# A change to a kernel

A Trainium2 kernel in raw Bass. Each change is traced through the code before it is run; then its result is given, and at the end why.

## The inputs

From the reference program:

~~~python
kernel_name = 'mk_sandwich_d1_jaxref_r4_856e08'
~~~

The reference program's inputs, by name, type and shape:

~~~text
L0_attn_hidden_states: float32 [4, 1024, 512]
L0_attn_W_in: float32 [512, 2048]
L0_attn_b_in: float32 [2048]
L0_attn_conv_w: float32 [4, 1024]
L0_attn_conv_b: float32 [1024]
L0_attn_W_x: float32 [1024, 160]
L0_attn_W_dt: float32 [128, 1024]
L0_attn_b_dt: float32 [1024]
L0_attn_W_out: float32 [1024, 512]
L0_attn_b_out: float32 [512]
L0_attn_a_log: float32 [1024, 16]
L0_attn_d_param: float32 [1024]
L0_ffn_SU_ug: float32 [512]
L0_ffn_SU_dp: float32 [2048]
L0_ffn_Wscale_ug: float32 [4096]
L0_ffn_Wscale_dp: float32 [512]
L0_ffn_W_up: float32 [2048, 512]
L0_ffn_W_gate: float32 [2048, 512]
L0_ffn_W_down: float32 [512, 2048]
~~~

## The kernel

This version passes the check below. Parts that the changes do not touch are left out, as marked.

~~~python
import concourse.bass as bass
from concourse import mybir
from contextlib import ExitStack
F32 = mybir.dt.float32
F32R = mybir.dt.float32r
ALU = mybir.AluOpType
ACT = mybir.ActivationFunctionType
P = 128
DM, DI, NST, DTR, KC = 512, 1024, 16, 128, 4
FF = 2048
BATCH, SEQ = 4, 1024
TOK = BATCH * SEQ
EPS = 1e-5
BIG = 3.0e38
T = 256
TB = T // P
NCH = TOK // T
CPB = SEQ // T
KT = DM // P
DT = DI // P
HALO = KC - 1
def wait_first(eng, sem, value, passed):
    eng.wait_ge(sem, value)
    eng.sem_inc(passed, 1)
def mamba_block(nc, x, W, scratch_bc, x2):
    ctx = ExitStack()
    with ctx:
        def sb(name, shape, dt=F32):
            return ctx.enter_context(nc.sbuf_tensor(name, shape, dt))
        def pb(name, shape):
            return ctx.enter_context(nc.psum_tensor(name, shape, F32))
        def sem(name):
            return ctx.enter_context(nc.semaphore(name))
        w_in = sb("w_in", [P, KT, 2 * DI])
        w_x = sb("w_x", [P, DT, DTR + 2 * NST])
        w_dt = sb("w_dt", [P, DI])
# ... lines 37 to 39 left out
        ident = sb("ident", [P, P])
# ... lines 41 to 46 left out
        a_neg = sb("a_neg", [P, DT, NST])
        lim = sb("lim", [P, NCH + 1, 2])
        lim_now = sb("lim_now", [P, 2])
# ... lines 50 to 60 left out
        xnT = [sb(f"xnT{i}", [P, KT, T]) for i in range(2)]
        hid = sb("hid", [P, DT, HALO + T])
        soft_e = hid[:, :, 0:T]
        soft_w = sb("soft_w", [P, DT, T])
        conv = [sb(f"conv{i}", [P, DT, T]) for i in range(2)]
        delta = [sb(f"delta{i}", [P, DT, T]) for i in range(2)]
        gate = sb("gate", [P, DT, T])
        u = sb("u", [P, DT, T])
        dtin = soft_w[:, 0, :]
        bc = soft_w[0:TB * 2 * NST, 1, 0:P]
        bcT = [sb(f"bcT{i}", [P, P // (2 * NST), 2 * NST]) for i in range(2)]
        NBG = 2
        NG = NST // NBG
# ... lines 74 to 91 stand in the diff
        bb_in = [sem("bb_in0"), sem("bb_in1")]
        e_done = sem("e_done"); w_done = sem("w_done"); q_done = sem("q_done"); ln_done = sem("ln_done")
        lq_done = sem("lq_done"); delta_done = sem("delta_done"); u_done = sem("u_done")
        da_done = sem("da_done"); da0_raw = sem("da0_raw"); da0_done = sem("da0_done"); inject_done = sem("inject_done"); prod_done = sem("prod_done"); dbx_done = sem("dbx_done"); half_done = sem("half_done"); scan_done = sem("scan_done")
        carry_done = sem("carry_done"); h_turned = sem("h_turned"); acc_done = sem("acc_done")
        y_turned = sem("y_turned"); y_skip = sem("y_skip"); y_gated = sem("y_gated"); out_mm = sem("out_mm")
        st2_done = sem("st2_done"); mv2_done = sem("mv2_done"); veps2_done = sem("veps2_done")
        rstd2_done = sem("rstd2_done"); shift2_done = sem("shift2_done"); res_done = sem("res_done")
        z_done = sem("z_done")
        NLOAD, NLATE = 8, 6
        sp_passed, pe_passed, dve_passed, pool_passed = (sem(f"{e}_passed") for e in ("sp", "pe", "dve", "pool"))
        FRONT_UNITS = ["xT"] * KT + ["hid"] * DT + ["conv"] * DT + ["dtin", "bcT"] + ["bc"] * TB + ["dt"] * DT
        U_FRONT, U_ALL = len(FRONT_UNITS), len(FRONT_UNITS) + DT
        assert U_FRONT % 4 == 0 and U_ALL % 4 == 0
        O_XT, O_HID, O_CONV = 0, KT, KT + DT
        O_DTIN = O_CONV + DT
        O_BCT = O_DTIN + 1
# ... lines 109 to 111 left out
        def unit(c, i):
            if isinstance(c, int) and c < 0:
                return i
            return c * U_ALL + (U_FRONT + i)
        def gate_unit(c, i, has_front):
            return unit(c, i + (O_GATE if has_front else 0))
# ... lines 118 to 131 left out
        def schedule(iteration, front0, epilogue):
# ... lines 133 to 137 left out
            return pair, lambda: (iteration(NCH - 1, (NCH - 1) % 2, True, False), epilogue())
        def run(eng, iteration, front0, epilogue):
            pair, finish = schedule(iteration, front0, epilogue)
            with eng.Fori(0, (NCH - 2) // 2) as p:
# ... lines 142 to 144 left out
        def _(sp):
            sp.dma_start(xb[:, :, :], x[0, :, :].rearrange("(a p) m -> p a m", p=P)).then_inc(x_in, 16)
            w_in_dram = W["W_in"].rearrange("(k p) n -> p k n", p=P)
            for dst, src in ((ident[:, :], W["ident"]), (taps[:, :, :], W["conv_w"]), (b_in[:, :], W["b_in"]),
                             (b_conv[:, :], W["conv_b"]), (b_dt[:, :], W["b_dt"]), (d_skip[:, :], W["d_param"]),
                             (a_neg[:, :, :], W["a_log"]), (w_in[:, :, 0:DI], w_in_dram[:, :, 0:DI])):
                sp.dma_start(dst, src).then_inc(loaded, 16)
            for dst, src in ((w_x[:, :, :], W["W_x"].rearrange("(k p) n -> p k n", p=P)), (w_dt[:, :], W["W_dt"]),
                             (w_in[:, :, DI:], w_in_dram[:, :, DI:]),
# ... lines 154 to 156 left out
            def b_rows(c, g):
                sp.dma_start(bb[g % 2][:, :, :],
                             scratch_bc[bass.ds(c, 1), NBG * g:NBG * (g + 1), :].broadcast_to([P, NBG, T])
                             ).then_inc(bb_in[g % 2], 16)
            def store_bc(c1):
                wait_first(sp, m_evac, unit(c1 - 1, O_BC + TB - 1) + 1, sp_passed)
                for tb in range(TB):
                    sp.dma_start(scratch_bc[bass.ds(c1, 1), :, tb * P:(tb + 1) * P].rearrange("a n t -> (a n) t"),
                                 bc[2 * NST * tb:2 * NST * (tb + 1), :]).then_inc(bc_stored, 16)
            def first_rows(c1, g, first):
                if g == 0:
                    wait_first(sp, bc_stored, 16 * TB * (c1 + 1), sp_passed)
                if not first:
                    wait_first(sp, dbx_done, (c1 - 1) * NST + NST - NBG + NBG * g, sp_passed)
# ... lines 171 to 175 left out
            def iteration(c, par, has_back, has_front):
                if has_front:
                    if isinstance(c, int) and c == 0:
                        wait_first(sp, m_filled, KT, sp_passed)
                    elif not isinstance(c, int):
                        wait_first(sp, m_filled, unit(c - 1, O_XT + KT - 1) + 1, sp_passed)
                    sp.dma_start(xb[:, :, :], x[bass.ds(c + 1, 1), :, :].rearrange("q (a p) m -> p (q a) m", p=P)).then_inc(x_in, 16)
                def more_rows(groups):
                    for g in groups:
                        wait_first(sp, dbx_done, c * NST + NBG * (g - 1), sp_passed)
                        b_rows(c, g)
                more_rows(range(2, 4))
                if has_back:
                    if has_front:
                        wait_first(sp, m_filled, unit(c, O_XT + KT - 1) + 1, sp_passed)
                    sp.dma_start(xb[:, :, :], x[bass.ds(c - 1, 1), :, :].rearrange("q (a p) m -> p (q a) m", p=P)).then_inc(res_in, 16)
                more_rows(range(4, NG - 1))
                if has_front:
                    store_bc(c + 1)
                more_rows([NG - 1])
                if has_front:
                    first_rows(c + 1, 0, False)
                    first_rows(c + 1, 1, False)
                if has_back:
                    wait_first(sp, z_done, TB * c, sp_passed)
                    sp.dma_start(x2[bass.ds(c - 1, 1), :, :].rearrange("q (a p) m -> p (q a) m", p=P), xb[:, :, :]).then_inc(x2_stored, 16)
                    wait_first(sp, x2_stored, 16 * c, sp_passed)
            def epilogue():
                sp.dma_start(xb[:, :, :], x[NCH - 1, :, :].rearrange("(a p) m -> p a m", p=P)).then_inc(res_in, 16)
                wait_first(sp, z_done, TB * NCH, sp_passed)
                sp.dma_start(x2[NCH - 1, :, :].rearrange("(a p) m -> p a m", p=P), xb[:, :, :]).then_inc(x2_stored, 16)
                wait_first(sp, x2_stored, 16 * NCH, sp_passed)
            run(sp, iteration, front0, epilogue)
        @block.tensor
        def _(pe):
            def take(i, number):
                if i % 2 == 0 and not (isinstance(number, int) and number < 4):
# ... lines 213 to 215 left out
            def xT(c, kt, par):
# ... lines 217 to 220 left out
                for tb in range(TB):
                    mm = pe.transpose(pM[:, slot_of(O_XT + kt), tb * P:(tb + 1) * P],
                                      xb[:, tb, kt * P:(kt + 1) * P], ident[:, :])
                mm.then_inc(m_filled, 1)
            def in_proj(c, i, column, src):
                take(i, unit(c, i))
                for kt in range(KT):
                    mm = pe.matmul(pM[:, slot_of(i), :], w_in[:, kt, column:column + P], src[:, kt, :],
                                   start=(kt == 0), stop=(kt == KT - 1))
                mm.then_inc(m_filled, 1)
# ... lines 231 to 234 left out
            def conv_taps(c, dt):
# ... lines 236 to 238 left out
                for k in range(KC):
                    mm = pe.matmul(pM[:, slot_of(O_CONV + dt), :], diag[:, dt * KC + k, :], hid[:, dt, k:k + T],
                                   start=(k == 0), stop=(k == KC - 1))
                mm.then_inc(m_filled, 1)
            def x_proj(c, par):
                pe.wait_ge(conv_done, c + 2)
                take(O_DTIN, unit(c, O_DTIN))
                for dt in range(DT):
                    mm = pe.matmul(pM[:, slot_of(O_DTIN), :], w_x[:, dt, 0:DTR], conv[1 - par][:, dt, :],
                                   start=(dt == 0), stop=(dt == DT - 1))
                mm.then_inc(m_filled, 1)
            def bc_proj(c, par):
                for tb in range(TB):
                    for dt in range(DT):
                        mm = pe.matmul(pM[:, slot_of(O_BCT), tb * 2 * NST:(tb + 1) * 2 * NST],
                                       conv[1 - par][:, dt, tb * P:(tb + 1) * P], w_x[:, dt, DTR:],
                                       start=(dt == 0), stop=(dt == DT - 1))
                mm.then_inc(m_filled, 1)
            def turn_bc(c, par):
                pe.wait_ge(m_evac, unit(c, O_BCT) + 1)
                for tb in range(TB):
                    take(O_BC + tb, unit(c, O_BC + tb))
                    pe.transpose(pM[:, slot_of(O_BC + tb), 0:P], bcT[1 - par][:, :, :].rearrange("p a n -> p (a n)"),
                                 ident[:, :]).then_inc(m_filled, 1)
            def dt_proj(c, par):
                for dt in range(DT):
                    take(O_DT + dt, unit(c, O_DT + dt))
                    pe.matmul(pM[:, slot_of(O_DT + dt), :], w_dt[:, dt * P:(dt + 1) * P], dtin[:, :],
                              start=True, stop=True).then_inc(m_filled, 1)
            def gates(c, dt, par, has_front):
                n = gate_unit(c, dt, has_front)
                take(dt, n)
                for kt in range(KT):
                    mm = pe.matmul(pM[:, slot_of(dt), :], w_in[:, kt, DI + dt * P:DI + (dt + 1) * P], xnT[par][:, kt, :],
                                   start=(kt == 0), stop=(kt == KT - 1))
                mm.then_inc(m_filled, 1)
            def turn_h(c, n):
# ... lines 276 to 286 stand in the diff
                for j in range(DT // 2):
                    if j >= 2:
                        pe.wait_ge(y_skip, (c - 1) * DT + 2 * (j - 1))
                    for a in range(2):
                        for tb in range(TB):
                            mm = pe.transpose(pX[:, j % 2, a * T + tb * P:a * T + (tb + 1) * P],
                                              acc[:, tb, (2 * j + a) * P:(2 * j + a + 1) * P], ident[:, :])
                    mm.then_inc(y_turned, 1)
            def out_proj(c, steps):
                for i in steps:
                    tb, dt = divmod(i, DT + 1)
                    if i == 0:
                        pe.wait_ge(y_gated, c)
                    if dt < DT:
                        pe.matmul(pX[:, tb, :], gate[:, dt, tb * P:(tb + 1) * P], w_out[:, dt, :], start=(dt == 0), stop=False)
                    else:
                        pe.matmul(pX[:, tb, :], ones[:, :], b_out[:, :], start=False, stop=True).then_inc(out_mm, 1)
            def iteration(c, par, has_back, has_front):
                for n in range(NST):
                    if n:
                        turn_h(c, n - 1)
                    elif has_back:
                        turn_h(c - 1, NST - 1)
                    if has_back:
                        if n == 1:
                            turn_y(c)
                        for dt in PE_GATES_LATE.get(n, ()):
                            gates(c - 1, dt, 1 - par, True)
                    if has_front:
                        if n == 2:
                            for kt in range(KT):
                                xT(c, kt, par)
                        for dt in PE_HID.get(n, ()):
                            hidden(c, dt, par)
                        for dt in PE_CONV.get(n, ()):
                            conv_taps(c, dt)
                        if n == 9:
                            if has_back:
                                out_proj(c, PE_OUT[n])
                            x_proj(c, par)
                        if n == 10:
                            bc_proj(c, par)
                        if n == 11:
                            turn_bc(c, par)
                            dt_proj(c, par)
                    if has_back and n in PE_OUT and not (n == 9 and has_front):
                        out_proj(c, PE_OUT[n])
                    for dt in PE_GATES.get(n, ()):
                        gates(c, dt, par, has_front)
            def front0():
# ... lines 337 to 340 left out
                    hidden(-1, dt, 1)
                pe.wait_ge(setup_d, DT * KC)
                for dt in range(DT):
                    conv_taps(-1, dt)
                pe.wait_ge(loaded_late, 16 * NLATE)
                x_proj(-1, 1)
                bc_proj(-1, 1)
                turn_bc(-1, 1)
                dt_proj(-1, 1)
            def epilogue():
                turn_h(NCH - 1, NST - 1)
                for dt in sum(PE_GATES_LATE.values(), ()):
                    gates(NCH - 1, dt, (NCH - 1) % 2, False)
                turn_y(NCH)
                out_proj(NCH, range(TB * (DT + 1)))
            run(pe, iteration, front0, epilogue)
        @block.scalar
        def _(act):
            def full(i, number):
                act.wait_ge(m_filled, number + (2 if i % 2 == 0 else 1))
            def xT(c, par):
# ... lines 362 to 364 left out
            def hidden(c, dt, par):
                if dt == 0:
                    act.wait_ge(halo_done, c + 2)
# ... lines 368 to 370 left out
            def conv_out(c, dt, par):
                if dt == 0 and not (isinstance(c, int) and c < 1):
# ... lines 373 to 379 left out
            def x_proj(c, par):
                full(O_DTIN, unit(c, O_DTIN))
                if not (isinstance(c, int) and c < 0):
                    act.wait_ge(delta_done, c + 1)
                act.activation(dtin[:, :], pM[:, O_DTIN % 4, :], ACT.Copy).then_inc(m_evac, 1)
                full(O_BCT, unit(c, O_BCT))
                act.activation(bcT[1 - par][:, 0:TB, :],
                               pM[:, O_BCT % 4, 0:TB * 2 * NST].rearrange("p (a n) -> p a n", a=TB), ACT.Copy).then_inc(m_evac, 1)
            def turn_bc(c):
                for tb in range(TB):
                    rows = slice(tb * 2 * NST, (tb + 1) * 2 * NST)
                    full(O_BC + tb, unit(c, O_BC + tb))
                    act.activation(bc[rows, :], pM[rows, (O_BC + tb) % 4, 0:P], ACT.Copy).then_inc(m_evac, 1)
            def dt_proj(c, par):
                for dt in range(DT):
                    full(O_DT + dt, unit(c, O_DT + dt))
                    act.activation(delta[1 - par][:, dt, :], pM[:, (O_DT + dt) % 4, :], ACT.Identity,
                                   bias=b_dt[:, dt:dt + 1]).then_inc(m_evac, 1)
            def soft_abs(c, par):
                act.wait_ge(m_evac, unit(c, O_DT + DT - 1) + 1)
                act.activation(soft_e, delta[1 - par][:, :, :], ACT.Abs).then_inc(e_done, 1)
            def soft_exp(c):
                act.wait_ge(e_done, 2 * (c + 1) + 1)
                act.activation(soft_e, soft_e, ACT.Exp, scale=-1.0).then_inc(e_done, 1)
            def soft_ln(c):
                act.wait_ge(q_done, c + 2)
                act.activation(soft_w[:, :, :], soft_w[:, :, :], ACT.Ln).then_inc(ln_done, 1)
# ... lines 407 to 420 stand in the diff
                full(dt, gate_unit(c, dt, has_front))
                act.activation(gate[:, dt, :], pM[:, dt % 4, :], ACT.Identity,
                               bias=b_in[:, DT + dt:DT + dt + 1]).then_inc(m_evac, 1)
            def late_gates(c, has_front, which):
                for dt in which:
                    gates(c, dt, has_front)
                if which and which[-1] == DT - 1:
                    act.wait_ge(m_evac, gate_unit(c, DT - 1, has_front) + 1)
                    act.activation(gate[:, :, :], gate[:, :, :], ACT.Silu).then_inc(gate_done, 1)
            def iteration(c, par, has_back, has_front):
# ... lines 431 to 437 stand in the diff
                        gates(c, dt, has_front)
                    if has_front:
                        for dt in ACT_HID_MID.get(n, ()):
                            hidden(c, dt, par)
                        for dt in ACT_CONV_MID.get(n, ()):
# ... lines 443 to 449 stand in the diff
                        gates(c, dt, has_front)
                    if has_front:
                        if n == 3:
                            xT(c, par)
                        for dt in ACT_HID_END.get(n, ()):
                            hidden(c, dt, par)
                        for dt in ACT_CONV_END.get(n, ()):
# ... lines 457 to 469 left out
            def front0():
                act.wait_ge(loaded, 16 * NLOAD)
                act.activation(a_neg[:, :, :], a_neg[:, :, :], ACT.Exp).then_inc(setup_a, 1)
# ... lines 473 to 486 left out
            def epilogue():
                late_gates(NCH - 1, False, range(DT))
            run(act, iteration, front0, epilogue)
        @block.vector
        def _(dve):
# ... lines 492 to 494 left out
                    dve.bn_stats(stats[:, tb, :], xb[:, tb, :]).then_inc(stats_done, 1)
                for tb in range(TB):
                    wait_first(dve, stats_done, TB * (c + 1) + tb + 1, dve_passed)
                    dve.bn_aggr(mv[:, tb, :], stats[:, tb, :]).then_inc(mv_done, 1)
            def norm(c):
                dve.wait_ge(rstd_done, c + 2)
                for tb in range(TB):
# ... lines 502 to 510 stand in the diff
                dve.tensor_scalar(hid[:, :, 0:HALO], hid[:, :, T:T + HALO], lim_now[:, 0:1], lim_now[:, 1:2],
                                  ALU.max, ALU.min).then_inc(halo_done, 1)
            def soft_q(c):
                dve.wait_ge(w_done, c + 2)
                dve.scalar_tensor_tensor(soft_e, soft_w[:, :, :], -1.0, soft_e, ALU.add, ALU.subtract).then_inc(q_done, 1)
            def soft_end(c, par):
                dve.wait_ge(ln_done, c + 2)
                dve.tensor_tensor(soft_w[:, :, :], soft_w[:, :, :], soft_e, ALU.subtract).then_inc(lq_done, 1)
# ... lines 519 to 557 stand in the diff
                    for a in range(2):
                        dt = 2 * j + a
                        dve.scalar_tensor_tensor(conv[1 - par][:, dt, :], conv[1 - par][:, dt, :], d_skip[:, dt:dt + 1],
                                                 pX[:, j % 2, a * T:(a + 1) * T], ALU.mult, ALU.add).then_inc(y_skip, 1)
            def out_stats(c, tb):
                dve.wait_ge(out_mm, TB * (c - 1) + tb + 1)
                dve.bn_stats(stats2[:, tb, :], pX[:, tb, :]).then_inc(st2_done, 1)
                wait_first(dve, st2_done, TB * (c - 1) + tb + 1, dve_passed)
                dve.bn_aggr(mv2[:, tb, :], stats2[:, tb, :]).then_inc(mv2_done, 1)
            def out_norm(c):
                dve.wait_ge(rstd2_done, c)
                dve.wait_ge(res_in, 16 * c)
                for tb in range(TB):
                    dve.scalar_tensor_tensor(shift2[:, tb:tb + 1], mv2[:, tb, 0:1], -1.0, rstd2[:, tb:tb + 1],
                                             ALU.mult, ALU.mult).then_inc(shift2_done, 1)
                for tb in range(TB):
                    dve.wait_ge(shift2_done, TB * (c - 1) + tb + 1)
                    dve.tensor_scalar(xb[:, tb, :], xb[:, tb, :], shift2[:, tb:tb + 1], None, ALU.add).then_inc(res_done, 1)
                for tb in range(TB):
                    dve.wait_ge(res_done, TB * (c - 1) + tb + 1)
                    dve.scalar_tensor_tensor(xb[:, tb, :], pX[:, tb, :], rstd2[:, tb:tb + 1], xb[:, tb, :],
                                             ALU.mult, ALU.add).then_inc(z_done, 1)
            def iteration(c, par, has_back, has_front):
# ... lines 581 to 599 stand in the diff
                        out_norm(c)
                    if has_front and n == 12:
                        soft_q(c)
# ... lines 603 to 609 stand in the diff
                dve.wait_ge(loaded, 16 * NLOAD)
                for dt in range(DT):
                    for k in range(KC):
                        dve.tensor_scalar(diag[:, dt * KC + k, :], ident[:, :], taps[:, dt, k:k + 1], None,
                                          ALU.mult).then_inc(setup_d, 1)
                dve.wait_ge(setup_a, 1)
                dve.tensor_scalar(a_neg[:, :, :], a_neg[:, :, :], -1.0, None, ALU.mult).then_inc(setup_d, 1)
# ... lines 617 to 623 stand in the diff
                out_norm(NCH)
            run(dve, iteration, front0, epilogue)
        @block.gpsimd
        def _(pool):
            def rsqrt(c, which):
                m, ve, r, sm, sv, sr = ((mv, veps, rstd, mv_done, veps_done, rstd_done),
                                        (mv2, veps2, rstd2, mv2_done, veps2_done, rstd2_done))[which]
                wait_first(pool, sm, TB * (c + 1), pool_passed)
                pool.tensor_scalar(ve[:, :], m[:, :, 1], EPS, 1.0, ALU.add, ALU.mult).then_inc(sv, 1)
                pool.wait_ge(sv, c + 1)
                pool.tensor_tensor(r[:, :], ve[:, :], half[:, :], ALU.pow).then_inc(sr, 1)
            def make_u(c, par, i):
                tiles = slice(i * DT // 2, (i + 1) * DT // 2)
                if i == 0:
                    pool.wait_ge(delta_done, c + 2)
# ... lines 639 to 644 stand in the diff
                rows = bb[g % 2][:, n % NBG:n % NBG + 1, :].broadcast_to([P, tiles.stop - tiles.start, T])
                pool.tensor_tensor(dbx[n % 2][:, tiles, :], u[:, tiles, :], rows, ALU.mult).then_inc(done if first else prod_done, 1)
                if first:
                    return
                if save_count is not None:
                    pool.wait_ge(carry_done, save_count)
                    pool.tensor_tensor(da0[:, n, :], da0[:, n, :], carry[:, n, :], ALU.mult).then_inc(inject_done, 1)
                    pool.wait_ge(inject_done, save_count)
                pool.wait_ge(prod_done, count)
                pool.tensor_tensor(dbx[n % 2][:, tiles, 0], dbx[n % 2][:, tiles, 0], da0[:, n, tiles], ALU.add).then_inc(done, 1)
            def first_product(c, par, i):
# ... lines 656 to 662 stand in the diff
                    pool.wait_ge(da0_done, c + 1)
                product(c, 0, slice(i * DT // 2, (i + 1) * DT // 2), (half_done, dbx_done)[i],
                        (c - 1) * (NST + 1) + i + 1, (c - 1) * NST + 1 if i == 0 else None)
            def b_times_u(c, n, par):
# ... lines 667 to 674 stand in the diff
                if not (isinstance(c, int) and c == -1):
                    pool.wait_ge(dbx_done, NST * (c + 1))
                if isinstance(c, int) and c == -1:
                    pool.wait_ge(setup_d, DT * KC + 1)
                pool.tensor_tensor(da0[:, :, :], a_neg[:, :, :].rearrange("p d n -> p n d"),
                                   delta[1 - par][:, :, 0:1].rearrange("p d a -> p a d").broadcast_to([P, NST, DT]),
                                   ALU.mult).then_inc(da0_raw, 1)
            def one_plus_e(c):
                pool.wait_ge(e_done, 2 * (c + 2))
                wait_first(pool, bc_stored, 16 * TB * (c + 2), pool_passed)
                pool.tensor_scalar(soft_w[:, :, :], soft_e, 1.0, 1.0, ALU.add, ALU.mult).then_inc(w_done, 1)
            def gating(c, par):
                pool.wait_ge(y_skip, DT * c)
                pool.wait_ge(gate_done, c)
                pool.tensor_tensor(gate[:, :, :], conv[1 - par][:, :, :], gate[:, :, :], ALU.mult).then_inc(y_gated, 1)
            def iteration(c, par, has_back, has_front):
                first_product(c, par, 1)
# ... lines 692 to 697 stand in the diff
                        gating(c, par)
                    if has_front and n == 13:
                        one_plus_e(c)
                if has_front:
                    decay0(c, par)
                    first_product(c + 1, 1 - par, 0)
                if has_back:
# ... lines 705 to 719 stand in the diff
                first_product(0, 0, 0)
            def epilogue():
                gating(NCH, NCH % 2)
                rsqrt(NCH - 1, 1)
            run(pool, iteration, front0, epilogue)
HT = FF // P
T2 = 512
# ... lines 727 to 731 left out
def hadamard_block(nc, W, scratch_w):
    ctx = ExitStack()
    with ctx:
        def sb(name, shape, dt=F32):
            return ctx.enter_context(nc.sbuf_tensor(name, shape, dt))
        def sem(name):
            return ctx.enter_context(nc.semaphore(name))
# ... lines 739 to 764 left out
        before = [sum(len(s) for _, s in JOBS[:j]) for j in range(len(JOBS) + 1)]
# ... lines 766 to 793 left out
        def butterflies(eng, j, s, mine):
# ... lines 795 to 804 left out
            if mine == "plus":
                eng.tensor_tensor(d0, s0, s1, ALU.add)
# ... lines 807 to 810 left out
        def _(dve):
            dve.wait_ge(small_in, 64)
            dve.tensor_scalar(su_ug[:, :], su_ug[:, :], float(DM) ** -0.5, None, ALU.mult).then_inc(su_done, 1)
            dve.tensor_scalar(su_dp[:, :], su_dp[:, :], float(FF) ** -0.5, None, ALU.mult).then_inc(su_done, 1)
# ... lines 815 to 817 left out
            for t in range(TILES):
# ... lines 819 to 821 left out
                dve.scalar_tensor_tensor(scaled[i // GROUP % NS][:, t % GROUP, :], ps[i % 4][:, :], su_dp[:, t:t + 1],
                                         wscale[:, :], ALU.mult, ALU.mult).then_inc(down_evac, 1)
# ... lines 824 to 840 left out
        def _(act):
            act.wait_ge(su_done, 2)
            for i in range(2 * TILES):
# ... lines 844 to 846 left out
                act.activation(scaled[i // GROUP % NS][:, t % GROUP, :], ps[i % 4][:, :], ACT.Copy,
                               scale=su_ug[:, t // 4:t // 4 + 1]).then_inc(evac, 1)
def ffn_block(nc, x2, W, scratch_w, scratch_part, out):
    ctx = ExitStack()
    with ctx:
        def sb(name, shape, dt=F32):
            return ctx.enter_context(nc.sbuf_tensor(name, shape, dt))
        def pb(name):
            return ctx.enter_context(nc.psum_tensor(name, [P, T2], F32))
        def sem(name):
            return ctx.enter_context(nc.semaphore(name))
# ... lines 858 to 867 left out
        ident = sb("ident2", [P, P])
# ... lines 869 to 872 left out
        pT = [pb(f"pT{i}") for i in range(2)]
        pg = [pb(f"pg{i}") for i in range(2)]
        pu = [pb(f"pu{i}") for i in range(2)]
        po = [pb(f"po{i}") for i in range(2)]
# ... lines 877 to 886 left out
        sp_passed, dve_passed, pool_passed = (sem(f"f_{e}_passed") for e in ("sp", "dve", "pool"))
# ... lines 888 to 910 left out
        def ck_is(ck, value):
            return isinstance(ck, int) and ck == value
# ... lines 913 to 921 left out
        def _(sp):
            sp.dma_start(ident[:, :], W["ident"]).then_inc(small_in, 16)
            sp.dma_start(scale_ug[:, :], W["Wscale_ug"]).then_inc(small_in, 16)
            def load_xs(chunk, step_no):
                if not (isinstance(step_no, int) and step_no == 0):
                    wait_first(sp, xT_filled, KT * step_no, sp_passed)
                sp.dma_start(xs[:, :, :], x2[bass.ds(chunk, 1), :, :].rearrange("c (a p) m -> p (c a) m", p=P)).then_inc(xs_in, 16)
            def step(half_no, ck, base, more):
# ... lines 930 to 934 left out
                rows = lambda t: t[bass.ds(ck, 1), :, :].rearrange("c (a p) m -> p (c a) m", p=P)
# ... lines 936 to 938 left out
                else:
                    if not (isinstance(ck, int) and ck == 0):
# ... lines 941 to 949 left out
        def _(pool):
# ... lines 951 to 959 left out
            def rsqrt(count, m, ve, r, m_sem, v_sem, r_sem):
                wait_first(pool, m_sem, TB2 * count, pool_passed)
                pool.tensor_scalar(ve[:, :, 0], m[:, :, 1], EPS, 1.0, ALU.add, ALU.mult).then_inc(v_sem, 1)
# ... lines 963 to 966 left out
            def first(step_no):
# ... lines 968 to 983 left out
            run(pool, first, step)
        @block.tensor
        def _(pe):
            pe.wait_ge(small_in, 32)
            def turn_x(step_no, tiles):
                pe.wait_ge(xn_done, TB2 * (step_no + 1))
                for kt in tiles:
                    if kt >= 2:
                        pe.wait_ge(x_lo, KT * step_no + kt - 1)
                    for tb in range(TB2):
                        mm = pe.transpose(pT[kt % 2][:, tb * P:(tb + 1) * P], xs[:, tb, kt * P:(kt + 1) * P], ident[:, :])
                    mm.then_inc(xT_filled, 1)
            PASSES = ((0, 0), (0, 1), (1, 0))
            def step(half_no, ck, base, more):
                i = ck + base
                pe.wait_ge(x_lo, KT * (i + 1))
                for ft in range(FT):
                    for bank, which, freed, filled in ((pg, 1, silu_done, gate_mm), (pu, 0, p_done, up_mm)):
# ... lines 1002 to 1005 left out
                        elif ck_is(ck, 0) and ft == 0:
                            pe.wait_ge(w_lo, half_no * PIECES + UG)
                        for kt in range(KT):
                            for n, (a, b) in enumerate(PASSES):
                                lo = which * FH + ft * P
                                mm = pe.matmul(bank[ft % 2][:, :], wug[a][:, kt, lo:lo + P], xT[b][:, kt, :],
                                               start=(kt == 0 and n == 0), stop=(kt == KT - 1 and n == len(PASSES) - 1))
                        mm.then_inc(filled, 1)
# ... lines 1014 to 1017 left out
                for tb in range(TB2):
                    if more and tb == 1:
                        turn_x(i + 1, range(2, KT))
                    if tb == 0 and not (isinstance(i, int) and i == 0):
                        pe.wait_ge(o_evac, TB2 * i)
                    elif tb >= 2:
                        pe.wait_ge(o_evac, TB2 * i + tb - 1)
                    for ft in range(FT):
                        if tb == 0:
                            pe.wait_ge(p_lo, FT * i + ft + 1)
                        for n, (a, b) in enumerate(PASSES):
                            mm = pe.matmul(po[tb % 2][:, :], prod[a][:, ft, tb * P:(tb + 1) * P], wd[b][:, ft, :],
                                           start=(ft == 0 and n == 0), stop=(ft == FT - 1 and n == len(PASSES) - 1))
                    mm.then_inc(down_mm, 1)
            run(pe, lambda step_no: turn_x(step_no, range(KT)), step)
        @block.scalar
        def _(act):
# ... lines 1035 to 1048 left out
            def step(half_no, ck, base, more):
                i = ck + base
                for ft in range(FT):
# ... lines 1052 to 1056 left out
                    act.activation(s_gate[ft % 2][:, :], pg[ft % 2][:, :], ACT.Silu,
                                   scale=scale_ug[:, HT + f:HT + f + 1]).then_inc(silu_done, 1)
                    act.wait_ge(p_done, FT * i + ft + 1)
                    if ft == 0 and not (isinstance(i, int) and i == 0):
# ... lines 1061 to 1065 left out
                if half_no == 0:
                    for tb in range(TB2):
                        act.wait_ge(down_mm, TB2 * i + tb + 1)
                        if tb == 0 and not (isinstance(i, int) and i == 0):
# ... lines 1070 to 1073 left out
        def _(dve):
# ... lines 1075 to 1087 left out
            def norm(step_no):
                dve.wait_ge(rstd_done, step_no + 1)
                for tb in range(TB2):
                    dve.tensor_scalar(xs[:, tb, :], xs[:, tb, :], mv[:, tb, 0:1], rstd[:, tb, :],
                                      ALU.subtract, ALU.mult).then_inc(xn_done, 1)
# ... lines 1093 to 1101 left out
            def step(half_no, ck, base, more):
                i = ck + base
                for ft in range(FT):
# ... lines 1105 to 1110 left out
                    dve.scalar_tensor_tensor(p[ft % 2][:, :], pu[ft % 2][:, :], scale_ug[:, f:f + 1], s_gate[ft % 2][:, :],
                                             ALU.mult, ALU.mult).then_inc(p_done, 1)
# ... lines 1113 to 1122 left out
                if half_no:
                    for tb in range(TB2):
# ... lines 1125 to 1127 left out
                        dve.tensor_tensor(part[:, tb, :], po[tb % 2][:, :], part[:, tb, :], ALU.add).then_inc(o_evac, 1)
# ... lines 1129 to 1134 left out
                    for tb in range(TB2):
                        dve.tensor_scalar(part[:, tb, :], part[:, tb, :], omv[:, tb, 0:1], orstd[:, tb, :],
                                          ALU.subtract, ALU.mult).then_inc(o_normed, 1)
                    for tb in range(TB2):
                        dve.wait_ge(o_normed, TB2 * ck + tb + 1)
                        dve.tensor_tensor(res[:, tb, :], res[:, tb, :], part[:, tb, :], ALU.add).then_inc(o_done, 1)
# ... lines 1141 to 1145 left out
def kernel(**inputs):
# ... lines 1147 to 1156 left out
    for name in _INS:
# ... lines 1158 to 1161 left out
        elif short == "a_log":
            a = a.reshape(DT, P, NST).transpose(1, 0, 2)
        elif short in ("W_up", "W_gate", "W_down"):
            a = a.T
        elif short in by_partition:
            a = a.reshape(-1, P).T
        give(short, a)
    give("ident", np.eye(P, dtype=np.float32))
# ... lines 1170 to 1175 left out
    scratch_bc = nc.dram_tensor("scratch_bc", (NCH, 2 * NST, T), F32, kind="Internal").ap()
    x = W["hidden_states"].rearrange("b l m -> (b l) m").rearrange("(c t) m -> c t m", t=T)
# ... lines 1178 to 1182 left out
    mamba_block(nc, x, W, scratch_bc, x2.rearrange("(c t) m -> c t m", t=T))
# ... lines 1184 to 1187 left out
~~~

## The check

Each version is built for the chip and then run in the instruction-level simulator with its race detector on. The run must end, and the outputs must be finite and agree with the reference within bounds. A version can fail by a data race, a semaphore race, a deadlock, NaN or inf, wrong values, a read of memory that it has not written, or a refusal by the build. The simulator fills memory that was never written with NaN and refuses most reads of bytes that still belong to an earlier tile.

## Change 1, to the kernel above

~~~diff
--- before.py
+++ after.py
@@ -74,18 +74,19 @@
         bb = [sb(f"bb{i}", [P, NBG, T]) for i in range(2)]
         dbx = [sb(f"dbx{i}", [P, DT, T]) for i in range(2)]
         h = [sb(f"h{i}", [P, DT, T]) for i in range(2)]
-        da = sb("da", [P, DT, T])
         carry = sb("carry", [P, NST, DT])
         da0 = sb("da0", [P, NST, DT])
         acc = sb("acc", [P, TB, DI])
-        hT = [pb(f"hT{i}", [P, DI]) for i in range(2)]
+        NQ, DQ = 4, DT // 4
+        hT = pb("hT", [P, DI])
+        da = [pb(f"decay{i}", [P, DQ, T]) for i in range(2)]
         pM = pb("pM", [P, 4, T])
         pX = pb("pX", [P, 2, DM])
         loaded = sem("loaded"); loaded_late = sem("loaded_late"); setup_d = sem("setup_d"); setup_p = sem("setup_p"); setup_a = sem("setup_a")
         x_in = sem("x_in"); res_in = sem("res_in"); x2_stored = sem("x2_stored")
         stats_done = sem("stats_done"); mv_done = sem("mv_done"); veps_done = sem("veps_done")
         rstd_done = sem("rstd_done"); xn_done = sem("xn_done")
-        halo_done = sem("halo_done"); lim_done = sem("lim_done")
+        da_zeroed = sem("da_zeroed"); halo_done = sem("halo_done"); lim_done = sem("lim_done")
         m_filled = sem("m_filled"); m_evac = sem("m_evac")
         conv_done = sem("conv_done"); gate_done = sem("gate_done")
         bc_stored = sem("bc_stored")
@@ -276,11 +277,11 @@
                 for tb in range(TB):
                     i = TB * n + tb
                     if tb == 0:
-                        pe.wait_ge(scan_done, c * (NST * 2) + 2 * (n + 1))
-                    if not (isinstance(c, int) and c == 0 and i < 2):
-                        pe.wait_ge(acc_done, c * (NST * TB) + i - 1)
+                        pe.wait_ge(scan_done, c * (NST * NQ) + NQ * (n + 1))
+                    if not (isinstance(c, int) and c == 0 and i < 1):
+                        pe.wait_ge(acc_done, c * (NST * TB) + i)
                     for dt in range(DT):
-                        mm = pe.transpose(hT[i % 2][:, dt * P:(dt + 1) * P], h[n % 2][:, dt, tb * P:(tb + 1) * P], ident[:, :])
+                        mm = pe.transpose(hT[:, dt * P:(dt + 1) * P], h[n % 2][:, dt, tb * P:(tb + 1) * P], ident[:, :])
                     mm.then_inc(h_turned, 1)
             def turn_y(c):
                 pe.wait_ge(acc_done, c * (NST * TB))
@@ -407,14 +408,18 @@
             def first_decay(c):
                 act.wait_ge(da0_raw, c + 2)
                 act.activation(da0[:, :, :], da0[:, :, :], ACT.Exp).then_inc(da0_done, 1)
-            def exps(c, n, par, hf):
-                if n == 0 and hf == 0:
-                    act.wait_ge(delta_done, c + 1)
-                if not (isinstance(c, int) and c == 0 and n == 0):
-                    act.wait_ge(scan_done, c * (NST * 2) + 2 * n + hf - 1)
-                for dt in range(hf * DT // 2, (hf + 1) * DT // 2):
-                    e = act.activation(da[:, dt, 1:], delta[par][:, dt, 1:], ACT.Exp, scale=a_neg[:, dt, n:n + 1])
-                e.then_inc(da_done, 1)
+            def exps(c, n, par, quarters):
+                for q in quarters:
+                    if n == 0 and q == 0:
+                        act.wait_ge(delta_done, c + 1)
+                    if isinstance(c, int) and c == 0 and n == 0 and q < 2:
+                        act.wait_ge(da_zeroed, 2)
+                    else:
+                        act.wait_ge(scan_done, c * (NST * NQ) + NQ * n + q - 1)
+                    for j in range(DQ):
+                        dt = DQ * q + j
+                        e = act.activation(da[q % 2][:, j, 1:], delta[par][:, dt, 1:], ACT.Exp, scale=a_neg[:, dt, n:n + 1])
+                    e.then_inc(da_done, 1)
             def gates(c, dt, has_front):
                 if dt == 0 and not (isinstance(c, int) and c == 0):
                     act.wait_ge(out_mm, TB * c)
@@ -431,7 +436,7 @@
                 for n in range(NST):
                     if n == 0 and not (isinstance(c, int) and c == 0):
                         first_decay(c - 1)
-                    exps(c, n, par, 0)
+                    exps(c, n, par, (0, 1))
                     if has_back:
                         late_gates(c - 1, True, ACT_GATES_LATE_MID.get(n, ()))
                     for dt in ACT_GATES_MID.get(n, ()):
@@ -443,7 +448,7 @@
                             conv_out(c, dt, par)
                         if n == 12:
                             turn_bc(c)
-                    exps(c, n, par, 1)
+                    exps(c, n, par, (2, 3))
                     if has_back:
                         late_gates(c - 1, True, ACT_GATES_LATE_END.get(n, ()))
                     for dt in ACT_GATES_END.get(n, ()):
@@ -502,9 +507,6 @@
                     dve.tensor_scalar(xb[:, tb, :], xb[:, tb, :], mv[:, tb, 0:1], rstd[:, tb:tb + 1],
                                       ALU.subtract, ALU.mult).then_inc(xn_done, 1)
             def halo(c):
-                if not (isinstance(c, int) and c < 1):
-                    dve.wait_ge(carry_done, c * NST)
-                dve.tensor_copy(lim_now[:, :], lim[:, bass.ds(c + 1, 1), :].rearrange("p a b -> p (a b)")).then_inc(lim_done, 1)
                 dve.wait_ge(lim_done, c + 2)
                 if not (isinstance(c, int) and c < 0):
                     dve.wait_ge(m_evac, unit(c - 1, O_DT + DT - 1) + 1)
@@ -519,39 +521,33 @@
                 dve.wait_ge(lq_done, c + 2)
                 dve.scalar_tensor_tensor(delta[1 - par][:, :, :], delta[1 - par][:, :, :], 0.0, soft_w[:, :, :],
                                          ALU.max, ALU.add).then_inc(delta_done, 1)
-            def scans(c, n):
-                if n:
-                    dve.wait_ge(dbx_done, c * NST + n + 1)
-                if not (isinstance(c, int) and c == 0 and n < 2):
-                    dve.wait_ge(h_turned, c * (NST * TB) + TB * (n - 1))
-                    dve.wait_ge(carry_done, c * NST + n - 1)
-                for hf in range(2):
-                    tiles = slice(hf * DT // 2, (hf + 1) * DT // 2)
-                    row = lambda t: t[:, tiles, :].rearrange("p d t -> p (d t)")
-                    dve.wait_ge(da_done, c * (NST * 2) + 2 * n + hf + 1)
-                    if n == 0:
-                        dve.wait_ge(*((half_done, c + 1) if hf == 0 else (dbx_done, c * NST + 1)))
-                    dve.tensor_tensor_scan(row(h[n % 2]), row(da), row(dbx[n % 2]), 0.0,
+            def scan_pair(c, n, first):
+                if first == 0:
+                    if n:
+                        dve.wait_ge(dbx_done, c * NST + n + 1)
+                    if not (isinstance(c, int) and c == 0 and n < 2):
+                        dve.wait_ge(h_turned, c * (NST * TB) + TB * (n - 1))
+                        dve.wait_ge(carry_done, c * NST + n - 1)
+                if n == 0:
+                    dve.wait_ge(*((half_done, c + 1) if first == 0 else (dbx_done, c * NST + 1)))
+                for q in range(first, first + 2):
+                    tiles = slice(q * DQ, (q + 1) * DQ)
+                    row = lambda t: t.rearrange("p d t -> p (d t)")
+                    dve.wait_ge(da_done, c * (NST * NQ) + NQ * n + q + 1)
+                    dve.tensor_tensor_scan(row(h[n % 2][:, tiles, :]), row(da[q % 2][:, :, :]), row(dbx[n % 2][:, tiles, :]), 0.0,
                                            ALU.mult, ALU.add).then_inc(scan_done, 1)
-            def save(c, n):
-                dve.wait_ge(scan_done, c * (NST * 2) + 2 * (n + 1))
-                if not (isinstance(c, int) and c == 0):
-                    dve.wait_ge(dbx_done, c * NST + n + 1)
-                dve.tensor_scalar(carry[:, n, :], h[n % 2][:, :, T - 1], lim_now[:, 1:2], lim_now[:, 0:1],
-                                  ALU.min, ALU.max).then_inc(carry_done, 1)
-            def add_h(c, n, par):
-                for tb in range(TB):
-                    i = TB * n + tb
-                    cn = bcT[par][:, tb, NST + n:NST + n + 1]
-                    dve.wait_ge(h_turned, c * (NST * TB) + i + 1)
-                    if n == 0:
-                        if not (isinstance(c, int) and c == 0):
-                            dve.wait_ge(y_turned, (DT // 2) * c)
-                        dve.tensor_scalar(acc[:, tb, :], hT[i % 2][:, :], cn, None, ALU.mult).then_inc(acc_done, 1)
-                    else:
-                        dve.wait_ge(acc_done, c * (NST * TB) + i - TB + 1)
-                        dve.scalar_tensor_tensor(acc[:, tb, :], hT[i % 2][:, :], cn, acc[:, tb, :],
-                                                 ALU.mult, ALU.add).then_inc(acc_done, 1)
+            def add_h(c, n, par, tb):
+                i = TB * n + tb
+                cn = bcT[par][:, tb, NST + n:NST + n + 1]
+                dve.wait_ge(h_turned, c * (NST * TB) + i + 1)
+                if n == 0:
+                    if not (isinstance(c, int) and c == 0):
+                        dve.wait_ge(y_turned, (DT // 2) * c)
+                    dve.tensor_scalar(acc[:, tb, :], hT[:, :], cn, None, ALU.mult).then_inc(acc_done, 1)
+                else:
+                    dve.wait_ge(acc_done, c * (NST * TB) + i - TB + 1)
+                    dve.scalar_tensor_tensor(acc[:, tb, :], hT[:, :], cn, acc[:, tb, :],
+                                             ALU.mult, ALU.add).then_inc(acc_done, 1)
             def skip(c, par):
                 for j in range(DT // 2):
                     dve.wait_ge(y_turned, (DT // 2) * (c - 1) + j + 1)
@@ -581,19 +577,22 @@
                 for n in range(NST):
                     if n == 1 and has_front:
                         norm_stats(c)
-                    if has_back and n == 0:
-                        add_h(c - 1, NST - 1, 1 - par)
-                        save(c - 1, NST - 1)
-                    if n == 0 and has_front:
+                    if n == 2 and has_front:
                         halo(c)
-                    scans(c, n)
+                    scan_pair(c, n, 0)
                     if n == 2 and has_front:
                         norm(c)
                     if has_back and n == 1:
                         skip(c, par)
                     if n:
-                        add_h(c, n - 1, par)
-                        save(c, n - 1)
+                        add_h(c, n - 1, par, 0)
+                    elif has_back:
+                        add_h(c - 1, NST - 1, 1 - par, 0)
+                    scan_pair(c, n, 2)
+                    if n:
+                        add_h(c, n - 1, par, 1)
+                    elif has_back:
+                        add_h(c - 1, NST - 1, 1 - par, 1)
                     if has_back and n in (13, 14):
                         out_stats(c, n - 13)
                     if has_back and n == 15:
@@ -603,7 +602,9 @@
                     if has_front and n == 13:
                         soft_end(c, par)
             def front0():
-                dve.wait_ge(setup_p, 7 + NCH // CPB + 1)
+                dve.wait_ge(setup_p, 6 + NCH // CPB + 1)
+                for t in da:
+                    dve.memset(t[:, :, 0:1], 0.0).then_inc(da_zeroed, 1)
                 norm_stats(-1)
                 halo(-1)
                 norm(-1)
@@ -617,7 +618,8 @@
                 soft_q(-1)
                 soft_end(-1, 1)
             def epilogue():
-                add_h(NCH - 1, NST - 1, (NCH - 1) % 2)
+                for tb in range(TB):
+                    add_h(NCH - 1, NST - 1, (NCH - 1) % 2, tb)
                 skip(NCH, NCH % 2)
                 for tb in range(TB):
                     out_stats(NCH, tb)
@@ -639,6 +641,18 @@
                     if not (isinstance(c, int) and c < 0):
                         pool.wait_ge(dbx_done, NST * (c + 1))
                 pool.tensor_tensor(u[:, tiles, :], delta[par][:, tiles, :], conv[par][:, tiles, :], ALU.mult).then_inc(u_done, 1)
+            def set_lim(c):
+                if not (isinstance(c, int) and c < 0):
+                    wait_first(pool, carry_done, c * NST, pool_passed)
+                pool.tensor_copy(lim_now[:, :], lim[:, bass.ds(c + 1, 1), :].rearrange("p a b -> p (a b)")).then_inc(lim_done, 1)
+            def save(c, n):
+                if n == 0:
+                    pool.wait_ge(lim_done, c + 2)
+                if not (isinstance(c, int) and c == 0):
+                    pool.wait_ge(dbx_done, c * NST + n + 1)
+                wait_first(pool, scan_done, c * (NST * NQ) + NQ * (n + 1), pool_passed)
+                pool.tensor_scalar(carry[:, n, :], h[n % 2][:, :, T - 1], lim_now[:, 1:2], lim_now[:, 0:1],
+                                   ALU.min, ALU.max).then_inc(carry_done, 1)
             def product(c, n, tiles, done, count, save_count):
                 g = n // NBG
                 first = isinstance(c, int) and c == 0
@@ -656,7 +670,7 @@
                 if i == 0:
                     pool.wait_ge(bb_in[0], 16 * ((NG // 2) * c + 1))
                     if not (isinstance(c, int) and c == 0):
-                        pool.wait_ge(scan_done, (c - 1) * (NST * 2) + 2 * (NST - 1))
+                        save(c - 1, NST - 2)
                 make_u(c - 1, par, i)
                 pool.wait_ge(u_done, 2 * c + i + 1)
                 if i == 0 and not (isinstance(c, int) and c == 0):
@@ -667,8 +681,10 @@
                 g = n // NBG
                 if n % NBG == 0:
                     pool.wait_ge(bb_in[g % 2], 16 * ((NG // 2) * c + g // 2 + 1))
-                if not (isinstance(c, int) and c == 0 and n < 2):
-                    pool.wait_ge(scan_done, c * (NST * 2) + 2 * (n - 1))
+                if n >= 2:
+                    save(c, n - 2)
+                elif not (isinstance(c, int) and c == 0):
+                    save(c - 1, NST - 1)
                 product(c, n, slice(0, DT), dbx_done, (c - 1) * (NST + 1) + n + 2, (c - 1) * NST + n + 1)
             def decay0(c, par):
                 pool.wait_ge(delta_done, c + 2)
@@ -692,6 +708,8 @@
                 for n in range(NST):
                     if n:
                         b_times_u(c, n, par)
+                    if n == 1:
+                        set_lim(c)
                     if n == 3 and has_front:
                         rsqrt(c + 1, 0)
                     if n == 4 and has_back:
@@ -705,15 +723,16 @@
                     rsqrt(c - 1, 1)
             def front0():
                 pool.memset(hid[:, :, :], 0.0).then_inc(setup_p, 1)
-                pool.memset(da[:, :, 0:1], 0.0).then_inc(setup_p, 1)
                 for t in bcT:
                     pool.memset(t[:, TB:, :], 0.0).then_inc(setup_p, 1)
                 pool.memset(half[:, :], -0.5).then_inc(setup_p, 1)
                 pool.memset(lim[:, :, 0:1], -BIG).then_inc(setup_p, 1)
                 pool.memset(lim[:, :, 1:2], BIG).then_inc(setup_p, 1)
-                pool.wait_ge(setup_p, 7)
+                pool.wait_ge(setup_p, 6)
                 for c in range(0, NCH + 1, CPB):
                     pool.memset(lim[:, c, :], 0.0).then_inc(setup_p, 1)
+                pool.wait_ge(setup_p, 6 + NCH // CPB + 1)
+                set_lim(-1)
                 rsqrt(0, 0)
                 one_plus_e(-1)
                 decay0(-1, 1)
~~~

### Trace

1. Hunks in order.
   - Allocation: `da` moves from SBUF to two PSUM tensors `decay0/1` [P,2,256]. `hT` goes from two [P,1024] tensors to one. `da_zeroed` is new, and NQ=4, DQ=2.
   - PE `turn_h`: `scan_done` is now counted in fours, the `acc_done` wait goes from `i - 1` to `i`, and the target is the single `hT`.
   - ACT `exps`: quarters into `da[q % 2]`, called as (0,1) and (2,3).
   - DVE `halo`: loses its carry wait and the `lim_now` copy.
   - DVE `scans` becomes `scan_pair`, `save` leaves DVE, and `add_h` takes one `tb`.
   - DVE `iteration`: halo moves to n=2, and scan pairs interleave with `add_h`.
   - DVE `front0` and epilogue: two memsets, `setup_p` threshold 6+5, and a `tb` loop.
   - Pool: new `set_lim` and `save`; saves are placed in `first_product` and `b_times_u`; `set_lim(c)` runs at n=1; `front0` has one memset fewer.

2. PSUM space. `hT` takes 4096 B, `decay0` and `decay1` 2048 B each, `pM` 4096 B and `pX` 4096 B. The sum is 16384 B, exactly 8 banks. Before, two `hT` of 4096 B plus `pM` and `pX` gave the same total. Each decay tensor is one whole bank and starts on a 2 KiB boundary in this order, so it fits.

3. Is every operand legal in its new place? ACT writes fp32 to PSUM, which the Trainium skill's PSUM page allows. The scan has `row(da[...])` from PSUM and `dbx` from SBUF, so one PSUM tensor input. The DVE memset is fp32. Pool's `save` reads `h`, `lim_now` and writes `carry`, all SBUF, so GpSimd touches no PSUM. Nothing is illegal here.

4. Who writes column 0 of `da`? `dve.memset(t[:, :, 0:1], 0.0)` runs for both tensors and raises `da_zeroed` to 2. ACT waits `da_zeroed` 2 at c=0, n=0, q=0 and 1, and writes only `1:`. Each scan waits on `da_done`. Every dt restarts with decay 0, so the quarter rows chain correctly.

5. Can ACT overwrite a bank under a DVE scan? Global quarter index k=64c+4n+q waits `scan_done >= k-1`. For k=2 that is 1, so scan 0 is done and `da[0]` is free. For c=1, n=0, q=0 it is 63, so scan index 62 is done. The last, k=1023, waits 1022. The opposite bank may be in use by DVE, but it is a different bank. Ordered.

6. `hT` reuse. Transpose set i waits `acc_done >= 32c + i`, so every earlier `add_h` has read the buffer. DVE waits `h_turned >= 32c + i + 1`. The memory is safe. The price is that tb=1 now needs the tb=0 accumulation of the same n, which the old `i - 1` did not; step 9 takes that up.

7. Pool saves. Is `h[n % 2]` saved before it is overwritten?
   - scan (c,n) waits `carry_done >= 16c+n-1`. For n=2 that is 16c+1: `save(c,0)` in `b_times_u(c,2)`.
   - n=0 needs 16c-1: `save(c-1,14)` in `first_product(c,...,0)`.
   - n=1 needs 16c: `save(c-1,15)` in `b_times_u(c,1)`.
   
   Each save waits `scan_done` 64c+4(n+1), already reachable at that point, and this also frees `dbx[n % 2]`. No cycle arises between Pool and the scans.

8. `lim_now`. `set_lim(-1)` makes `lim_done` 1, and `set_lim(c)` makes it c+2. `halo(c)` and `save(c,0)` both wait c+2. `save(c-1,15)` precedes `set_lim(c)`, which waits `carry_done` 16c, so the old limit serves the old chunk. Does `set_lim(c+1)` overwrite the limit under `halo(c)`? Pool has waited `delta_done` c+2 in `decay0(c)`, and delta depends on hidden, which waits on `halo_done` c+2. Setup counts: 1 (hid) + 2 (`bcT`) + 1 (half) + 2 (lim) = 6, then limits at 0, 4, 8, 12 and 16 make 11, equal to `6 + NCH // CPB + 1`. All agree.

9. Does the stricter `hT` wait fit the order of the queues? At c=0 there is no back half. PE at n=1 issues `turn_h(0,0)`: tb=0 has no accumulation wait, and tb=1 waits `acc_done >= 1`. DVE at n=1 runs `scan_pair(0,1,0)`, then `add_h(0,0,par,0)`, giving 1. PE proceeds.
   A middle n, say c=0, n=7: PE in `turn_h(0,6)` waits `acc_done` 12 for tb=0 and 13 for tb=1. The 13th comes from `add_h(0,6,par,0)` after `scan_pair(0,7,0)`, whose exps precede ACT's mid work. This closes for ACT work that takes PE work of the same or an earlier step; the tables that set those steps are left out.

10. Now an iteration with `has_back`, c=1.
    - DVE n=0: `scan_pair(1,0,0)`, `add_h(0,15,..,0)`, `scan_pair(1,0,2)`, `add_h(0,15,..,1)`. `acc_done` reaches 32. PE's `turn_h(0,15)` needs 30 and 31, both of which come.
    - PE n=1: `turn_h(c, n - 1)` = `turn_h(1,0)` stands before `if n == 1: turn_y(c)`. tb=0, i=0: `scan_done` 68 and `acc_done` 32 are met, and `h_turned` becomes 33. tb=1, i=1: `pe.wait_ge(acc_done, c * (NST * TB) + i)` = 33.
    - The increment to 33 is `add_h(1,0,par,0)`. DVE at n=1 runs `scan_pair(1,1,0)`, then `if has_back and n == 1: skip(c, par)`, and only then `add_h(c, n - 1, par, 0)`.
    - `skip(1)` with j=0 waits `y_turned >= 4*(1-1)+0+1` = 1. The only increment of `y_turned` is in `turn_y`, first called as `turn_y(1)`, which sits behind `turn_h(1,0)` tb=1 on PE.

11. Could anything break that cycle? `y_turned` is 0: c=0 has no back half, so no `turn_y` ran. `acc_done` comes only from `add_h`, and DVE issues in order. PE's wait is in its own stream, so `turn_y` cannot pass it. The old text waited `acc_done >= 32c + i - 1` = 32 for tb=1, already met before `skip`, so PE reached `turn_y`. With one `hT` buffer, PE waits for DVE's 33rd accumulation and DVE waits for PE's first y transpose. The cycle does not depend on timing or on the omitted step tables. Even if the split of iterations were unusual, the printed `iteration(NCH - 1, ..., True, False)` has the same order.

12. Remaining places. In the epilogue PE runs `turn_h` before `turn_y`, and DVE runs both `add_h` before `skip`, which would be sound. `halo` at n=2 waits `lim_done` c+2 from Pool's n=1, which needs nothing later from DVE.

13. Weighing: the space, operands, decay banks, saves and limits close. The cycle of step 10 is certain on every schedule, at n=1 of the first iteration with a back half. No earlier race or unwritten read was found. The forecast is a hang, with PE at `acc_done` 33 and DVE at `y_turned` 1.

Verdict before the run: it deadlocks (chance of passing: 3 in 100).

### Result

The version deadlocked.

~~~text
DeadlockException: Deadlock detected!
simulate(): machine quiescent with 41 timeline(s) still parked — deadlock:
  core 0 I-1354: parked on SemWait { wait: SyncWait { sync_type: semaphore, id: 153, ant_name: Some("acc_done"), wait_mode: sem_ge_reg, wait_value: None, wait_reg: Some("PE_tmp_1351") }, receive_overhead_ns: 29 }
  core 0 I-3494: park
~~~

## Trying a fix

Step 10 found this fault. The parked wait on `acc_done`, with its value in `PE_tmp_1351`, fits `turn_h(1,0)` tb=1, which needs 33; the cut message prints neither number nor DVE's side. `turn_y` must precede that wait: delaying `skip` cannot help, since `add_h` itself needs `y_turned` 4.

~~~diff
--- before.py
+++ after.py
@@ -305,4 +305,6 @@
             def iteration(c, par, has_back, has_front):
                 for n in range(NST):
+                    if has_back and n == 1:
+                        turn_y(c)
                     if n:
                         turn_h(c, n - 1)
@@ -310,6 +312,4 @@
                         turn_h(c - 1, NST - 1)
                     if has_back:
-                        if n == 1:
-                            turn_y(c)
                         for dt in PE_GATES_LATE.get(n, ()):
                             gates(c - 1, dt, 1 - par, True)
~~~

At c=1, `turn_y(1)` needs `acc_done` 32, complete at DVE's n=0, and the `y_skip` counts of `skip(1)`, so both proceed. `add_h(1,0,par,0)` then finds `y_turned` 4 and `h_turned` 33, and raises `acc_done` to 33. The same `acc_done` wait still guards `acc` and the earlier reads of `pX`. The remaining risk is a left-out late-gate step that the quarter-wise decay waits no longer tolerate; a pass is likely. Chance of passing: 84 in 100.

The patched version passed the check.

The pass confirms that `turn_y(c)` ahead of `turn_h(c, 0)` removes the cycle, and that no left-out gate step blocks the quarter-wise waits in the simulator; the patched version was not run on a chip. It cures the fault and keeps the whole change. Given up is the freedom to turn state 0 before `turn_y`, whose later tiles wait for `y_skip`. The epilogue needs no mending.

## Why change 1 failed

The deciding rule comes from the code: each engine passes its waits in stream order, so a wait cannot be met by an increment that needs work behind it in the same stream. The passing kernel has the same order of `turn_h` and `turn_y`. Two `hT` buffers and the wait `i - 1`, already met before `skip`, protected it.

A chip would hang too (not run), since the Trainium skill's hang page lists unsatisfiable semaphore waits as a cause.

The trace in hindsight. Steps 10 and 11 decided it, and they hold. The counts recomputed from the printed code agree: 16384 B of PSUM, scan waits 1, 63 and 1022, and setup total 11. Step 9 rested on left-out tables for the other values of n; the pass settles that doubt for the repaired order. The register wait in the message fits a loop iteration rather than c=0. No second fault showed, and the patched version keeps the decay banks, Pool saves and limits that the trace had cleared.

To carry over. When a buffer is taken away or a reuse wait tightens, check for each such wait whether the consumer reaches its increment only after another wait that the blocked engine must serve later in its own stream.
